# A change to a kernel

A Trainium2 kernel in raw Bass. Each change is traced through the code before it is run; then its result is given, and at the end why.

## The inputs

The reference program's inputs, by name, type and shape:

~~~text
x: int32 [8, 512]
L0_tok_W: float32 [8000, 192]
L0_attn_time_decay: float32 [192]
L0_attn_time_first: float32 [192]
L0_attn_time_mix_k: float32 [1, 1, 192]
L0_attn_time_mix_v: float32 [1, 1, 192]
L0_attn_time_mix_r: float32 [1, 1, 192]
L0_attn_Wk: float32 [192, 192]
L0_attn_Wv: float32 [192, 192]
L0_attn_Wr: float32 [192, 192]
L0_attn_Wo: float32 [192, 192]
L0_ffn_w_router: float32 [4, 192]
L0_ffn_gamma1: float32 [192]
L0_ffn_beta1: float32 [192]
L0_ffn_w1: float32 [1344, 192]
L0_ffn_b1: float32 [1344]
L0_ffn_w2: float32 [384, 960]
L0_ffn_b2: float32 [384]
L1_attn_ln1_w: float32 [192]
L1_attn_ln1_b: float32 [192]
L1_attn_ln2_w: float32 [192]
L1_attn_ln2_b: float32 [192]
L1_attn_in_proj_w: float32 [902, 192]
L1_attn_conv_w: float32 [512, 4]
L1_attn_conv_b: float32 [512]
L1_attn_dt_bias: float32 [6]
L1_attn_A_log: float32 [6]
L1_attn_D_skip: float32 [6]
L1_attn_ssm_norm_w: float32 [384]
L1_attn_out_proj_w: float32 [192, 384]
L1_attn_fc1_w: float32 [768, 192]
L1_attn_fc2_w: float32 [192, 384]
L1_ffn_Wr: float32 [192, 8]
L1_ffn_w1: float32 [8, 192, 768]
L1_ffn_w3: float32 [8, 192, 768]
L1_ffn_w2: float32 [8, 768, 192]
L1_ffn_s1: float32 [192, 768]
L1_ffn_s3: float32 [192, 768]
L1_ffn_s2: float32 [768, 192]
~~~

## The kernel

This version passes the check below. Parts that the changes do not touch are left out, as marked.

~~~python
from contextlib import ExitStack, contextmanager
import concourse.bass as bass
from concourse import mybir
ALU = mybir.AluOpType
ACT = mybir.ActivationFunctionType
F32 = mybir.dt.float32
BF16 = mybir.dt.bfloat16
I32 = mybir.dt.int32
AX_X = mybir.AxisListType.X
P = 128
C = 192
CH = C // 2
B, T = 8, 512
N = B * T
NB = N // P
J = T // P
U = 2
TURNS = B // U
VOCAB = 8000
NEG_HUGE = -1e38
DMA = 16
def need(eng, sem, t, per_turn, k, ago=0):
# ... lines 23 to 42 stand in the diff
    def pool_dma_sem(self, name):
        return self.whole.enter_context(self.nc.semaphore(name))
    def sems(self, names):
        return [self.sem(n) for n in names.split()]
def tile_maker(nc, ctx):
    def sb(name, shape, dt=F32):
        return ctx.enter_context(nc.sbuf_tensor(name, shape, dt))
    return sb
def psum_maker(nc, ctx):
    def ps(name, shape, dt=F32):
        return ctx.enter_context(nc.psum_tensor(name, shape, dt))
    return ps
def bc(ap, n):
    return ap.unsqueeze(len(ap.shape)).broadcast_to([*ap.shape, n])
def setup_constants(kit):
    nc = kit.nc
    sb = tile_maker(nc, kit.ctx)
    kit.h = sb("h", [P, NB, C])
    kit.ident = sb("ident", [P, P])
    kit.ident16 = sb("ident16", [P, P], BF16)
    kit.minus_half = sb("minus_half", [P, 8])
    kit.passed = kit.pool_dma_sem("passed")
    made = kit.sem("const_made")
    with nc.Block() as block:
        @block.gpsimd
        def _(pool):
            pool.memset(kit.ident[:, :], 0.0).then_inc(made, 1)
            pool.memset(kit.ident16[:, :], 0.0).then_inc(made, 1)
            pool.memset(kit.minus_half[:, :], -0.5).then_inc(made, 1)
            pool.wait_ge(made, 3)
            for m in (kit.ident, kit.ident16):
                pool.affine_select(out=m[:, :], in_=m[:, :], compare_op=ALU.not_equal, fill=1.0, base=0,
                                   pattern=[[-1, P]], channel_multiplier=1).then_inc(made, 1)
            pool.wait_ge(made, 5)
def ln_stats(dve, src, stats, mv, var_eps, eps):
# ... lines 78 to 83 left out
    return dve.tensor_scalar(var_eps[:, :], mv[:, :, 1], float(eps), None, ALU.add)
# ... lines 85 to 88 left out
        last = dve.tensor_scalar(out[:, j, :], src[:, j, :], mv[:, j, 0:1], rstd[:, j:j + 1],
                                 ALU.subtract, ALU.mult)
# ... lines 91 to 124 left out
def embed_and_route(kit, a, x1, bands, dealt, moe, work, spare):
    nc = kit.nc
    R = B * EXPERTS0
    with kit.phase() as ctx:
        sb, ps = tile_maker(nc, ctx), psum_maker(nc, ctx)
        tokens = sb("tokens", [P, NB], I32)
# ... lines 131 to 133 left out
        row_of = sb("row_of", [P, NB], I32)
# ... lines 135 to 161 left out
        bits = sb("bits", [P, 1], I32)
        cand = sb("b_cand", [P, 3], I32)
        next3 = sb("b_next3", [P, 3], I32)
        three = sb("b_three", [P, QUARTS, 3], I32)
        add = sb("b_add", [P, 1], I32)
# ... lines 167 to 180 left out
        ones, same, before = (away[:, 0, i * P:(i + 1) * P] for i in range(3))
# ... lines 182 to 186 left out
        (small_in, w_loaded, rows_ready, folded, zeroed, cleared, var_ready, rstd_ready, xn_ready, w_psum, w_read,
         met, gaps_ready, exps_ready, z_ready, out_psum, h_done, x1_ready, den_ready, logit_psum, logit_read) = kit.sems(
# ... lines 189 to 191 left out
        three_set, repeat_set, same_psum, same_ready, before_ready, counted, total_ready, ranked, offset_ready = kit.sems(
            "b_three_set b_repeat_set b_same_psum b_same_ready b_before_ready b_counted b_total_ready b_ranked b_offset_ready")
        shifted, exp_ready, probs_ready, score_psum, taken_ready, taken_psum = kit.sems(
            "b_shifted b_exp_ready b_probs_ready b_score_psum b_taken_ready b_taken_psum")
        moe_in, y_var, y_rstd, y_norm, y_scaled = kit.sems("a_moe_in a_y_var a_y_rstd a_y_norm a_y_scaled")
        rows_in = [kit.pool_dma_sem(f"a_rows_in{n}") for n in range(PAIRSEQ)]
        order = front_order()
        place = {key: n for n, key in enumerate(order)}
        block = ctx.enter_context(nc.Block())
        @block.sync
        def _(sp):
            sp.dma_start(tokens[:, :], a["x"]).then_inc(rows_ready, 16)
            for dst, src in ((decay[:, :], a["decay"]), (first[:, :], a["first"]), (mix[:, 0, :, :], a["mix"]),
                             (w_router[:, :, :], a["w_router"])):
                sp.dma_start(dst, src).then_inc(small_in, 16)
            sp.dma_start(w_raw, a["wkvr"]).then_inc(w_loaded, 16)
            sp.dma_start(wo[:, :, :], a["wo"]).then_inc(small_in, 16)
            sp.wait_ge(zeroed, 1)
            for p in range(PAIRSEQ):
                sp.wait_ge(rows_in[p], 2 * J * 16)
            for e in range(E8):
                sp.dma_start(dealt[e * CAP:(e + 1) * CAP, :].rearrange("(p r) c -> p (r c)", p=P), zeros)\
                  .then_inc(cleared, 16)
            for dst, src in ((moe.gamma[:, :], a["gamma1"].broadcast_to([P, C])),
                             (moe.beta[:, :], a["beta1"].broadcast_to([P, C])),
                             (moe.b2[:, :, :], a["b2"].broadcast_to([P, 2, C])),
                             (moe.w2_mlp[:, :, :], a["w2_mlp"][:, :, 0, :]), (moe.w2_other[:, :, :], a["w2_mlp"][:, :, 1, :]),
                             (moe.w2_att[:, :, :, :], a["w2_att"]), (moe.w1[:, :, :], a["w1"])):
                sp.dma_start(dst, src).then_inc(moe_in, 16)
            sp.wait_ge(cleared, 16 * E8)
        @block.gpsimd
        def _(pool):
            def gather(p):
                for b in range(2 * J * p, 2 * J * (p + 1)):
                    pool.indirect_dma_start(
                        out=kit.h[:, b, :], out_offset=None, in_=a["emb"],
                        in_offset=bass.IndirectOffsetOnAxis(ap=row_of[:, b:b + 1], axis=0)
                    ).then_inc(rows_in[p], 16)
            def roots(n):
                for i in range(n, n + 2):
                    pool.wait_ge(var_ready, i + 1)
                    ln_rstd(kit, pool, rstd[:, i % 2, :], var_eps[:, i % 2, :]).then_inc(rstd_ready, 1)
            pool.wait_ge(rows_ready, 17)
            kit.apart(pool)
            gather(0)
            pool.wait_ge(rows_in[0], 2 * J * 16)
            roots(0)
            kit.apart(pool)
            gather(1)
            pool.wait_ge(rows_in[1], 2 * J * 16)
            roots(2)
            kit.apart(pool)
            gather(2)
            roots(4)
            kit.apart(pool)
            gather(3)
            for n in range(6, 4 * PAIRSEQ - 2, 2):
                roots(n)
            pool.wait_ge(y_var, 1)
            ln_rstd(kit, pool, moe.rstd, moe.var_eps).then_inc(y_rstd, 1)
            roots(4 * PAIRSEQ - 2)
            for q in range(QUARTS):
                for n in range(3):
                    last = pool.memset(three[:, q, n:n + 1], (n + 1) << (TOP_BIT - 1 - 2 * q))
            last.then_inc(three_set, 1)
            pool.wait_ge(moe_in, 7 * 16)
            pool.wait_ge(y_norm, 1)
            pool.wait_ge(same_ready, 1)
            pool.affine_select(out=before, in_=same, compare_op=ALU.is_gt, fill=0.0, base=0,
                               pattern=[[1, P]], channel_multiplier=-1).then_inc(before_ready, 1)
            y = moe.y[:, :, 0:C]
            pool.tensor_tensor(y, y, moe.gamma[:, :].unsqueeze(1).broadcast_to([P, J, C]), ALU.mult).then_inc(y_scaled, 1)
            pool.tensor_tensor(moe.w2_mlp[:, :, :], moe.w2_mlp[:, :, :], moe.w2_other[:, :, :], ALU.add)
            pool.wait_ge(y_scaled, 1)
            pool.tensor_tensor(y, y, moe.beta[:, :].unsqueeze(1).broadcast_to([P, J, C]), ALU.add)
            pool.tensor_tensor(moe.w2_att[:, :, 0, :], moe.w2_att[:, :, 0, :], moe.w2_att[:, :, 1, :], ALU.add)
            pool.tensor_tensor(moe.b2[:, 0, :], moe.b2[:, 0, :], moe.b2[:, 1, :], ALU.add)
        @block.vector
        def _(dve):
# ... lines 271 to 356 left out
            dve.tensor_scalar(in_vocab[:, :], tok_f[:, :], float(VOCAB), None, ALU.is_lt)
            dve.tensor_scalar(tok_f[:, :], tok_f[:, :], 0.0, float(VOCAB), ALU.max, ALU.min)
            dve.drain()
            dve.tensor_tensor(in_vocab[:, :], in_vocab[:, :], tok_tmp[:, :], ALU.mult)
            dve.tensor_scalar(tok_f[:, :], tok_f[:, :], -float(VOCAB), None, ALU.add)
# ... lines 362 to 364 left out
            dve.tensor_scalar(row_of[:, :], tok_f[:, :], float(VOCAB), None, ALU.add).then_inc(rows_ready, 1)
# ... lines 366 to 433 left out
            def two_bits(q):
                dve.wait_ge(total_ready, q + 1)
                dve.tensor_scalar(reach[:, :], ps_k[:, 4:7], float(CAP0), 0.0, ALU.is_ge, ALU.add, accum_out=above[:, :])
                dve.drain()
                dve.tensor_scalar(add[:, :], above[:, :], float(1 << (TOP_BIT - 1 - 2 * q)), None, ALU.mult)
# ... lines 439 to 452 left out
            dve.tensor_scalar(room[:, :], ps_k[:, 0:1], -1.0, float(CAP0), ALU.mult, ALU.add)
# ... lines 454 to 471 left out
        @block.tensor
        def _(pe):
# ... lines 474 to 590 left out
        @block.scalar
        def _(act):
# ... lines 593 to 679 left out
def work_order(by_end=False):
    order = [("y", 0, c) for c in range(2)] + [("qk", 0, g) for g in range(G3)]
    for t in range(B + 1):
# ... lines 683 to 685 left out
        if prev:
            order.append(("at", t - 1, 2))
# ... lines 688 to 694 left out
        order.append(("mlp", t, 5))
# ... lines 696 to 705 left out
        order.append(("mx", t, 2))
        if ahead:
            order += [("v", t + 1, j) for j in range(3)]
        order.append(("at", t, 1))
# ... lines 710 to 714 left out
def moe_attention_ffn(kit, a, x1, bands, moe, ssm, spread):
    nc = kit.nc
    with kit.phase() as ctx:
        sb, ps = tile_maker(nc, ctx), psum_maker(nc, ctx)
# ... lines 719 to 740 left out
        (next_in, next_var, next_root, x_added, var_ready, rstd_ready, yn_ready, y_ready, qk_split, w_psum, w_by_act,
         w_by_dve, m_psum, m_read, mx_ready, mxT_ready, s_psum, e_ready, av_done, a_read, out_psum, o_read, h_done) = kit.sems(
# ... lines 743 to 746 left out
        parts_out = [kit.sem(f"c_parts_out{g}") for g in range(G3)]
        stack_in = [kit.sem(f"c_stack_in{g}") for g in range(G3)]
        order = work_order()
        place = {key: n for n, key in enumerate(order)}
        filled = {key: sum(k[0] != "out" for k in order[:n + 1]) for n, key in enumerate(order)}
        ended = work_order(by_end=True)
        by_act = {key: sum(map(read_by_act, ended[:n + 1])) for n, key in enumerate(ended)}
        by_dve = {key: n + 1 - by_act[key] for n, key in enumerate(ended)}
        block = ctx.enter_context(nc.Block())
        def bank(key):
            return ps_w[:, place[key] % BANKS, :]
        def reads(key):
            return (w_by_act, by_act[key]) if read_by_act(key) else (w_by_dve, by_dve[key])
        @block.sync
        def _(sp):
# ... lines 762 to 767 stand in the diff
                    sp.wait_ge(stack_in[g], t * STACK_LOADS * 16)
                sp.dma_start(spread[g], parts[:, g, :, :]).then_inc(parts_out[g], 16)
            def stacks_from_scratch(t, g):
                heads, q_at, k_at = slice(4 * g, 4 * g + 4), spread[g, 0:P // 2], spread[g, P // 2:P]
                sp.wait_ge(parts_out[g], t * 16 + 16)
                if t > 0:
                    sp.wait_ge(s_psum, (t - 1) * NS + (g + 1) * GS)
                for s in range(3):
                    for at in QUERY_SLOTS[s]:
                        sp.dma_start(qT[at * HD:(at + 1) * HD, heads, :],
                                     q_at[:, s, :].rearrange("(i d) n -> d i n", d=HD)).then_inc(stack_in[g], 16)
                    for at in KEY_SLOTS[s]:
                        sp.dma_start(kT[at * HD:(at + 1) * HD, heads, :],
                                     k_at[:, s, :].rearrange("(i d) n -> d i n", d=HD)).then_inc(stack_in[g], 16)
            def maxima_to_queries(t, g):
# ... lines 783 to 806 left out
        @block.gpsimd
        def _(pool):
            def finish_y(t):
                blocks = slice(t * J, (t + 1) * J)
                if t > 0:
                    pool.wait_ge(var_ready, t)
                    ln_rstd(kit, pool, rstd[:, :], var_eps[:, :]).then_inc(rstd_ready, 1)
                    pool.wait_ge(yn_ready, t)
                    pool.tensor_tensor(y[:, :, 0:C], y[:, :, 0:C], gamma[:, :].unsqueeze(1).broadcast_to([P, J, C]), ALU.mult)
                    pool.drain()
                    pool.tensor_tensor(y[:, :, 0:C], y[:, :, 0:C], beta[:, :].unsqueeze(1).broadcast_to([P, J, C]), ALU.add)
                    pool.drain()
                for n, (lo, hi) in enumerate(BANDS):
                    pool.tensor_tensor(y[:, :, lo:hi], y[:, :, lo:hi], bc(bands[:, 0, blocks, n], hi - lo), ALU.mult)
                pool.tensor_copy(y[:, :, C], bands[:, 0, blocks, 0]).then_inc(y_ready, 1)
            def finish_h(t):
                blocks = slice(t * J, (t + 1) * J)
                pool.tensor_tensor(kit.h[:, blocks, :], kit.h[:, blocks, :], x1[:, blocks, :], ALU.add)
                pool.wait_ge(o_read, 2 * t + 2)
                for n, (lo, hi) in enumerate(BANDS):
                    pool.tensor_tensor(o[:, :, lo:hi], o[:, :, lo:hi], bc(bands[:, 1, blocks, n], hi - lo), ALU.mult)
                pool.drain()
                pool.tensor_tensor(kit.h[:, blocks, :], kit.h[:, blocks, :], o[:, :, :], ALU.add).then_inc(h_done, 1)
            finish_y(0)
            finish_y(1)
            for t in range(B):
                if t + 2 < B:
                    finish_y(t + 2)
                if t > 0:
                    finish_h(t - 1)
            last = kit.h[:, (B - 1) * J:B * J, :]
            pool.tensor_tensor(last, last, x1[:, (B - 1) * J:B * J, :], ALU.add).then_inc(x_added, 1)
            pool.wait_ge(next_var, 1)
            ssm.norm_roots(kit, pool).then_inc(next_root, 1)
        @block.vector
        def _(dve):
# ... lines 843 to 879 left out
            def place_maxima(t, g):
# ... lines 881 to 886 left out
                dve.sem_inc(mxT_ready, 1)
# ... lines 888 to 898 left out
            def o_copy(t, k):
# ... lines 900 to 906 left out
                dve.sem_inc(o_read, 1)
# ... lines 908 to 987 left out
        @block.tensor
        def _(pe):
# ... lines 990 to 1088 left out
            def between(t):
                first = iter(range(LEAD, LEAD + BETWEEN))
                def row_maxima(count):
                    for _ in range(count):
# ... lines 1093 to 1165 left out
        @block.scalar
        def _(act):
# ... lines 1168 to 1221 left out
KD = DI // P
# ... lines 1223 to 1230 left out
        last, first = t >= 0, t + 1 < B
# ... lines 1232 to 1294 left out
def state_space_block(kit, a, ssm):
    nc = kit.nc
    with kit.phase() as ctx:
        sb, ps = tile_maker(nc, ctx), psum_maker(nc, ctx)
        R = J * NH
# ... lines 1300 to 1307 left out
        past = sb("past", [P, P])
# ... lines 1309 to 1331 left out
        whole = sb("whole", [P, J, KD])
# ... lines 1333 to 1354 left out
        (loaded, made, sel_ready, tables, picks, a_exp, w_scaled, w_psum, y_psum, c_moved, v1_ready, r1_ready, y_ready, abs_ready, e_ready, u_ready,
         l_ready, log_ready, parts_ready, conv_ready, conv_done, spread_ready, mt_ready, rest_ready, state_ready,
         yy_ready, totals_ready, decays_ready, ms_ready, rms_ready, v2_ready, r2_ready, y2_ready) = kit.sems(
# ... lines 1358 to 1360 left out
        by_act = {k: kit.sem(f"d_{k}_by_act") for k in "y x z row ec cb bt sq y2 g".split()}
        by_dve = {k: kit.sem(f"d_{k}_by_dve") for k in "dt sums xt new out a o".split()}
        per_seq = dict(y=2, dt=1, x=4, z=3, sums=1, row=6, ec=3, xt=4, bt=1, cb=1, new=3, sq=4, out=2, y2=2, g=3, a=3, o=2)
        order = ssm_order()
        place = {key: n for n, key in enumerate(order)}
        LOADS = 5
        block = ctx.enter_context(nc.Block())
        def bank(key):
            return ps_w[:, place[key] % SHARES, :]
        def count(k, t, i):
            return t * per_seq[k] + i + 1
        def by_head(x):
            return x.rearrange("p (h d) -> p h d", h=NH)
        @block.sync
        def _(sp):
# ... lines 1376 to 1381 stand in the diff
                    sp.wait_ge(w_psum, place["cb", t - 1, 0] + 1)
                    sp.wait_ge(spread_ready, (J - 1) * t)
                sp.dma_start(c_twice[0:DS, :], conv[DS:P, t % 2, 3, :]).then_inc(c_moved, 16)
                sp.dma_start(c_twice[DS:P, :], conv[DS:P, t % 2, 3, :]).then_inc(c_moved, 16)
        @block.gpsimd
        def _(pool):
            def rstd_1(t):
                pool.wait_ge(v1_ready, t)
                ssm.norm_roots(kit, pool).then_inc(r1_ready, 1)
            def make():
                pool.memset(ones[:, :], 1.0).then_inc(made, 1)
                pool.memset(after16[:, :, :], 0.0).then_inc(made, 1)
                pool.wait_ge(made, 2)
                pool.affine_select(out=upto[:, :], in_=ones[:, :], compare_op=ALU.is_ge, fill=0.0, base=0,
                                   pattern=[[1, P]], channel_multiplier=-1).then_inc(made, 1)
                pool.affine_select(out=past[:, :], in_=ones[:, :], compare_op=ALU.is_ge, fill=0.0, base=-1,
                                   pattern=[[-1, P]], channel_multiplier=1).then_inc(made, 1)
                pool.affine_select(out=after16[:, :, :], in_=after16[:, :, :], compare_op=ALU.is_ge, fill=LOWEST_LOG,
                                   base=0, pattern=[[0, 4], [1, P]], channel_multiplier=-1).then_inc(made, 1)
            def turn(t):
                ends, begins = t >= 0, t + 1 < B
                if ends:
                    pool.wait_ge(ms_ready, t + 1)
                    pool.tensor_tensor(rms[:, :], ms[:, :], kit.minus_half[:, 0:J], ALU.pow).then_inc(rms_ready, 1)
                    pool.wait_ge(v2_ready, t + 1)
                    pool.tensor_tensor(rstd2[:, :], var2[:, :], kit.minus_half[:, 0:J], ALU.pow).then_inc(r2_ready, 1)
                if begins:
                    u = t + 1
                    pool.wait_ge(decays_ready, u + 1)
                    for j in range(J):
                        if j == 2 and 0 <= t < B - 2:
                            rstd_1(t + 2)
                        pool.wait_ge(by_dve["xt"], count("xt", u, j))
                        pool.tensor_tensor(by_head(dtx_rest[:, j]), by_head(dtx[:, j]), bc(to_end[:, j, :], HP),
                                           ALU.mult).then_inc(rest_ready, 1)
            rstd_1(1)
            make()
            for t in range(-1, B):
                turn(t)
        @block.vector
        def _(dve):
# ... lines 1423 to 1505 left out
            def carry(t, j):
# ... lines 1507 to 1511 left out
                else:
                    dve.wait_ge(decays_ready, t + 1)
                    dve.tensor_tensor(state[:, j], state[:, j - 1], bc(whole[:, j, :], HP), ALU.mult)
# ... lines 1515 to 1517 left out
                dve.sem_inc(state_ready, 1)
# ... lines 1519 to 1633 left out
        @block.tensor
        def _(pe):
# ... lines 1636 to 1683 left out
            def running_sums(t):
# ... lines 1685 to 1691 left out
                pe.matmul(bank(key)[:, R:2 * R], past[:, :], flat, start=True, stop=True)
# ... lines 1693 to 1849 left out
        @block.scalar
        def _(act):
# ... lines 1852 to 1884 left out
            def decay(t):
# ... lines 1886 to 1889 left out
                for i in range(2):
                    here = slice(i * DS, (i + 1) * DS)
                    act.activation(whole[here], totals[here, 0].rearrange("p j (m i) -> p j m i", m=KD)[:, :, :, i], ACT.Exp)
# ... lines 1893 to 1969 left out
IT = INNER // P
CAP = 1280
SLOTS = E8 * CAP
NOWHERE = float(1 << 20)
# ... lines 1974 to 1980 left out
CB = 2
CT = CB * P
CHUNKS = CAP // CT
TILES = E8 * CHUNKS
IP = IT // 2
FR = IT + 2
def past(eng, sem, n):
    if n > 0:
        eng.wait_ge(sem, n)
def experts_tower(kit, a, dealt, out, out_rows):
    nc = kit.nc
    with kit.phase() as ctx:
        sb, ps = tile_maker(nc, ctx), psum_maker(nc, ctx)
# ... lines 1994 to 2005 left out
        tag = sb("r_tag", [P, NB], I32)
        weight = sb("weight", [P, 2, NB])
        slot = sb("slot", [P, 2, NB], I32)
# ... lines 2009 to 2022 left out
        before = sb("before", [P, P])
        hotT = sb("hotT", [E8, P])
        first_i = sb("first_i", [E8, 1], I32)
        first_f = sb("first_f", [E8, 1])
        first_slot = sb("first_slot", [P, 1])
        bits = sb("r_bits", [P, 1], I32)
        cand = sb("r_cand", [P, 3], I32)
        next3 = sb("r_next3", [P, 3], I32)
        three = sb("r_three", [P, QUARTS, 3], I32)
        add = sb("r_add", [P, 1], I32)
        above = sb("r_above", [P, 1])
        reach = sb("r_reach", [P, 3])
        count3 = sb("r_count3", [P, 3])
        count = sb("r_count", [P, 1])
        room = sb("r_room", [P, 1])
        offset = sb("r_offset", [P, 2])
        w13e = sb("m_w13", [P, 2, 3, INNER])
        w2e = sb("m_w2", [P, 2, IT, C])
        xe = sb("m_x", [P, 2, CB, CX])
        xeT = sb("m_xT", [P, 2, 2, CT])
        w_of = sb("m_w_of", [P, 2, CB])
        row_of = sb("m_row_of", [P, 2, CB], I32)
        o = sb("m_o", [P, 2, CB, C])
        ps_ts = ps("e_ps_ts", [P, 2, T])
        ps_g = ps("e_ps_g", [P, 2, T])
        ps_u = ps("e_ps_u", [P, 2, T])
        ps_o = ps("e_ps_o", [P, 2, T])
        ps_t = ps_ts[:, 0, :].rearrange("p (c n) -> p c n", c=2)
        ps_l = ps_ts[:, 1, 0:B * J * E8]
        ps_r = ps_ts[:, 1, 0:2 * P].rearrange("p (a b) -> p a b", a=2)
        ps_k = ps_ts[:, 1, 2 * P:2 * P + 8]
        ps_c = ps_o[:, 1, 0:P + 1]
        fe = f[:, :, :].rearrange("p m n -> p (m n)")[:, 0:2 * IT * CT].rearrange("p (k m n) -> p k m n", k=2, m=IT)
        gate_e = gate[:, :, :].rearrange("p b (k n) -> p b k n", k=2)
        ps_te = ps_ts[:, 0, :].rearrange("p (c n) -> p c n", c=2)
        ps_ge = [bank.rearrange("p (k n) -> p k n", k=2) for bank in (ps_g[:, 0, :], ps_g[:, 1, :], ps_ts[:, 1, :])]
        ps_ue = [bank.rearrange("p (k n) -> p k n", k=2) for bank in (ps_u[:, 0, :], ps_u[:, 1, :], ps_o[:, 1, :])]
        ps_oe = ps_o[:, 0, :].rearrange("p (r n) -> p r n", r=CB)
        wr_in, s_in, var_ready, rstd_ready, xn_ready, dup_ready, xT_psum, xT_ready, logit_psum = kit.sems(
            "e_wr_in e_s_in e_var_ready e_rstd_ready e_xn_ready e_dup_ready e_xT_psum e_xT_ready e_logit_psum")
        g_psum, g_ready, u_psum, f_ready, o_psum, h_done, out_set = kit.sems(
            "e_g_psum e_g_ready e_u_psum e_f_ready e_o_psum e_h_done e_out_set")
        made, made_f, same_psum, same_ready, before_ready, shifted, exp_ready = kit.sems(
            "r_made r_made_f r_same_psum r_same_ready r_before_ready r_shifted r_exp_ready")
# ... lines 2067 to 2078 stand in the diff
            def load_expert(e):
                for dst, src in ((w13e, a["w13e"]), (w2e, a["w2e"])):
                    sp.dma_start(dst[:, e % 2], src[e]).then_inc(w_in[e % 2], 16)
            sp.dma_start(wr[:, :, :], a["wr"]).then_inc(wr_in, 16)
            for dst, src in ((s13[:, :, :], a["s13"]), (s2[:, :, :], a["s2"])):
# ... lines 2084 to 2089 stand in the diff
                sp.dma_start(xe[:, n % 2, :, 0:CD], rows).then_inc(x_in[n % 2], 16)
                sp.dma_start(xe[:, n % 2, :, CD:CX], rows[:, :, TAGS + P:CD]).then_inc(x_in[n % 2], 16)
            load_rows(0)
            for s in range(B):
                blocks = slice(s * J, (s + 1) * J)
                sp.wait_ge(h_done, s + 1)
                sp.dma_start(out[:, blocks, :], kit.h[:, blocks, :]).then_inc(out_set, 16)
            for n in range(1, TILES):
                e, k = n // CHUNKS, n % CHUNKS
                past(sp, xeT_psum, n - 1)
                past(sp, meta_ready, n - 1)
                load_rows(n)
# ... lines 2102 to 2107 stand in the diff
                pool.wait_ge(var_ready, s + 1)
                past(pool, xn_ready, s - 1)
                ln_rstd(kit, pool, rstd[:, s % 2, :], var_eps[:, s % 2, :]).then_inc(rstd_ready, 1)
            root(0)
            pool.memset(hotT[:, :], 0.0).then_inc(made, 1)
            for e in range(E8):
                pool.memset(order[:, e:e + 1], float(E8 - e))
            root(1)
            pool.wait_ge(made, 1)
            pool.affine_select(out=hotT[:, :].rearrange("e (b f) -> e b f", f=E8),
                               in_=hotT[:, :].rearrange("e (b f) -> e b f", f=E8), compare_op=ALU.not_equal,
                               fill=1.0, base=0, pattern=[[0, LO], [-1, E8]], channel_multiplier=1)
            pool.memset(ones[:, :], 1.0)
            pool.iota(first_i[:, :], pattern=[[0, 1]], base=-1, channel_multiplier=CAP).then_inc(made, 1)
            root(2)
# ... lines 2123 to 2129 left out
            pool.iota(tag[:, :], pattern=[[-P, NB]], base=N, channel_multiplier=-1).then_inc(made, 1)
# ... lines 2131 to 2139 left out
            pool.wait_ge(dup_ready, B)
            pool.wait_ge(slot_ready, 1)
            kit.apart(pool)
            for k in range(2):
                if k == 1:
                    pool.tensor_copy(x1[:, :, 0], weight[:, 1, :]).then_inc(w1_ready, 1)
                    pool.wait_ge(w1_ready, 1)
                    kit.apart(pool)
                for b in range(NB):
                    pool.indirect_dma_start(
                        out=dealt, out_offset=bass.IndirectOffsetOnAxis(ap=slot[:, k, b:b + 1], axis=0),
                        in_=x1[:, b, 0:CD], in_offset=None, bounds_check=SLOTS - 1, oob_is_err=False
                    ).then_inc(scattered, 16)
                    if (b + 1) % 8 == 0:
                        pool.wait_ge(scattered, (k * NB + b + 1) * 16)
            pool.wait_ge(scattered, 2 * NB * 16)
            def meta(n):
                pool.wait_ge(x_in[n % 2], (n // 2 + 1) * 32)
                past(pool, oe_ready, n - 1)
                pool.tensor_copy(w_of[:, n % 2, :], xe[:, n % 2, :, 0])
                pool.tensor_scalar(row_of[:, n % 2, :], xe[:, n % 2, :, 1], -1.0, float(N), ALU.mult, ALU.add)\
                    .then_inc(meta_ready, 1)
            meta(0)
            for n in range(TILES):
                if n + 1 < TILES:
                    meta(n + 1)
# ... lines 2166 to 2180 stand in the diff
                dve.drain()
                ln_stats(dve, kit.h[:, s * J:(s + 1) * J, :], stats[:, s % 2], mv[:, s % 2], var_eps[:, s % 2], 1e-5)\
                    .then_inc(var_ready, 1)
            def norm_apply(s):
                dve.wait_ge(rstd_ready, s + 1)
                ln_apply(dve, x1[:, s * J:(s + 1) * J, TAGS:CD], kit.h[:, s * J:(s + 1) * J, :], mv[:, s % 2],
                         rstd[:, s % 2]).then_inc(xn_ready, 1)
            def hidden(q):
                s, m = q // IT, q % IT
                dve.wait_ge(g_ready, q + 1)
                dve.wait_ge(u_psum, q + 1)
                if m >= 2:
                    past(dve, o_psum, s)
                dve.tensor_tensor(f[:, q % FR, :], ps_u[:, q % 2, :], gate[:, q % 2, :], ALU.mult).then_inc(f_ready, 1)
            def residual(s):
# ... lines 2196 to 2279 left out
            def two_bits(q):
                dve.wait_ge(total_ready, q + 1)
                dve.tensor_scalar(reach[:, :], ps_k[:, 4:7], float(CAP), 0.0, ALU.is_ge, ALU.add, accum_out=above[:, :])
                dve.drain()
                dve.tensor_scalar(add[:, :], above[:, :], float(1 << (TOP_BIT - 1 - 2 * q)), None, ALU.mult)
# ... lines 2285 to 2314 left out
            dve.tensor_scalar(room[:, :], ps_k[:, 1:2], -1.0, float(CAP), ALU.mult, ALU.add)
# ... lines 2316 to 2334 left out
            dve.drain()
            for k, m8 in enumerate((mark8, score)):
                dve.tensor_reduce(slot_f[:, k, :], m8[:, :, :], AX_X, ALU.add)
            dve.drain()
            dve.tensor_copy(slot[:, :, :], slot_f[:, :, :]).then_inc(slot_ready, 1)
            for q in range(22, B * IT):
                if q % IT == 2:
                    residual(q // IT - 1)
                hidden(q)
            residual(B - 1)
            def times_gate(n, i):
                q = n * IP + i
                if i == 0:
                    past(dve, oe_psum, n - 1)
                dve.wait_ge(ge_ready, q + 1)
                dve.wait_ge(ue_psum, q + 1)
# ... lines 2351 to 2362 stand in the diff
                    times_gate(n, i)
                if n > 0:
                    weighted(n - 1)
            weighted(TILES - 1)
        @block.tensor
        def _(pe):
            def turned(s, half):
                pe.wait_ge(dup_ready, s + 1)
                past(pe, xT_ready, 2 * s + half)
                for r in range(2):
                    b = s * J + half * 2 + r
                    pe.transpose(ps_t[:, 0, r * P:(r + 1) * P], x1[:, b, TAGS:TAGS + P], kit.ident[:, :])
                    last = pe.transpose(ps_t[:, 1, r * P:(r + 1) * P], x1[:, b, TAGS + P:CX], kit.ident[:, :])
                last.then_inc(xT_psum, 1)
            def router(s):
# ... lines 2378 to 2383 left out
            def main(q):
                s, here = q // IT, slice(q % IT * P, (q % IT + 1) * P)
                past(pe, g_ready, q - 1)
                pe.matmul(ps_g[:, q % 2, :], s13[:, 0, here], xT[:, s, 0, :], start=True, stop=False)
                past(pe, f_ready, q - 1)
# ... lines 2389 to 2398 left out
            def pair_from_rest(q):
                s, here = q // IT, slice(q % IT * P, (q % IT + 1) * P)
                past(pe, g_ready, q - 1)
                past(pe, f_ready, q - 1)
# ... lines 2403 to 2416 left out
            def outputs_free(s):
                pe.wait_ge(f_ready, (s + 1) * IT)
                past(pe, h_done, s)
# ... lines 2420 to 2496 left out
            def turned_rows(n):
                pe.wait_ge(x_in[n % 2], (n // 2 + 1) * 32)
                past(pe, xeT_ready, n)
                for r in range(CB):
                    pe.transpose(ps_te[:, 0, r * P:(r + 1) * P], xe[:, n % 2, r, TAGS:TAGS + P], kit.ident[:, :])
                    last = pe.transpose(ps_te[:, 1, r * P:(r + 1) * P], xe[:, n % 2, r, TAGS + P:CX], kit.ident[:, :])
                last.then_inc(xeT_psum, 1)
            def part(m):
                return slice(m * P, (m + 1) * P)
            def row_halves(n):
                u, b = n // CHUNKS % 2, n % 2
                if n % CHUNKS == 0:
                    pe.wait_ge(w_in[u], (n // CHUNKS // 2 + 1) * 32)
                pe.wait_ge(xeT_ready, n + 1)
                past(pe, ge_ready, n * IP)
                past(pe, fe_ready, n * IP)
                for m in range(IT):
                    i, k = m // 2, m % 2
                    pe.matmul(ps_ge[i][:, k, :], w13e[0:HALF, u, 2, part(m)], xeT[0:HALF, b, 1, :],
                              start=k == 0, stop=False, skip_group_check=True)
                    pe.matmul(ps_ue[i][:, k, :], w13e[HALF:P, u, 2, part(m)], xeT[HALF:P, b, 1, :],
                              start=k == 0, stop=False, skip_group_check=True)
            def whole_rows(n, i):
                u, b = n // CHUNKS % 2, n % 2
                for dst, w, done in ((ps_ge[i], 0, ge_psum), (ps_ue[i], 1, ue_psum)):
                    for k in range(2):
                        last = pe.matmul(dst[:, k, :], w13e[:, u, w, part(2 * i + k)], xeT[:, b, 0, :], start=False,
                                         stop=k == 1, skip_group_check=True)
                    last.then_inc(done, 1)
            def outputs(n):
                u, b = n // CHUNKS % 2, n % 2
                pe.wait_ge(fe_ready, (n + 1) * IP)
                past(pe, oe_ready, n)
                for r in range(CB):
# ... lines 2531 to 2536 stand in the diff
                output(B - 1, j)
            turned_rows(0)
            pe.wait_ge(h_done, B)
            for n in range(TILES):
                row_halves(n)
                for i in range(IP):
                    whole_rows(n, i)
                if n + 1 < TILES:
                    turned_rows(n + 1)
                if n > 0:
                    outputs(n - 1)
            outputs(TILES - 1)
        @block.scalar
        def _(act):
            def widened(s):
                blocks = slice(s * J, (s + 1) * J)
                act.wait_ge(xn_ready, s + 1)
                act.activation(x1[:, blocks, CD:CX], x1[:, blocks, TAGS + P:CD], ACT.Copy).then_inc(dup_ready, 1)
            def x_copy(s, half):
                act.wait_ge(xT_psum, 2 * s + half + 1)
                act.activation(xT[:, s, :, half * 2 * P:(half + 1) * 2 * P], ps_t, ACT.Copy).then_inc(xT_ready, 1)
            def gated(q):
                act.wait_ge(g_psum, q + 1)
                past(act, f_ready, q - 1)
                act.activation(gate[:, q % 2, :], ps_g[:, q % 2, :], ACT.Silu).then_inc(g_ready, 1)
            widened(0)
            x_copy(0, 0)
            x_copy(0, 1)
            for q in range(7):
                widened(q + 1)
                x_copy(q + 1, 0)
                gated(q)
                x_copy(q + 1, 1)
            gated(7)
            act.wait_ge(shifted, 1)
            act.activation(probs[:, :, :], probs[:, :, :], ACT.Exp).then_inc(exp_ready, 1)
            for q in range(8, B * IT):
                gated(q)
            def rows_copy(n):
                act.wait_ge(xeT_psum, n + 1)
                act.activation(xeT[:, n % 2], ps_te, ACT.Copy).then_inc(xeT_ready, 1)
            def gated_pair(n, i):
                q = n * IP + i
                act.wait_ge(ge_psum, q + 1)
                if q < 2:
                    act.wait_ge(f_ready, B * IT)
                past(act, fe_ready, q - 1)
                act.activation(gate_e[:, q % 2], ps_ge[i], ACT.Silu).then_inc(ge_ready, 1)
            rows_copy(0)
            for n in range(TILES):
                for i in range(IP):
                    gated_pair(n, i)
                if n + 1 < TILES:
                    rows_copy(n + 1)
def store_output(kit, out):
    nc = kit.nc
    stored = kit.sem("stored")
    with nc.Block() as block:
        @block.sync
        def _(sp):
            sp.dma_start(out, kit.h[:, :, :]).then_inc(stored, 16)
            sp.wait_ge(stored, 16)
PHASES = 4
def lm_tower(nc, a, out_rows):
    out = out_rows.rearrange("(b p) c -> p b c", p=P)
    dealt = nc.dram_tensor("dealt", (SLOTS, CD), F32, kind="Internal").ap()
    spread = nc.dram_tensor("spread", (G3, P, 3, T), BF16, kind="Internal").ap()
    with ExitStack() as ctx:
        kit = Kit(nc, ctx)
        setup_constants(kit)
        if PHASES > 1:
            ssm = SsmInputs(tile_maker(nc, ctx))
            with ExitStack() as layer:
                sb = tile_maker(nc, layer)
                x1 = sb("x1", [P, NB, C])
                bands = sb("bands", [P, 2, NB, EXPERTS0])
                moe = MoeInputs(sb)
                embed_and_route(kit, a, x1, bands, dealt, moe, ssm.xm, ssm.w_in)
                moe_attention_ffn(kit, a, x1, bands, moe, ssm, spread)
        if PHASES > 2:
# ... lines 2617 to 2622 stand in the diff
    import numpy as np
    def rows(w):
        w = np.asarray(w)
        return np.ascontiguousarray(w.reshape(2, CH, w.shape[1]).transpose(1, 0, 2))
    def pair(w):
        w = np.asarray(w)
        return np.ascontiguousarray(np.concatenate([w, w]).reshape(3, P, *w.shape[1:]).swapaxes(0, 1))
    def halves(w):
        w = np.asarray(w)
        return np.ascontiguousarray(np.stack([w[0:P], np.concatenate([w[P:C], w[P:C]])], axis=1))
    def gate_up(w, u):
        w, u = np.asarray(w), np.asarray(u)
        both = np.concatenate([w[..., P:C, :], u[..., P:C, :]], axis=-2)
        return np.stack([w[..., 0:P, :], u[..., 0:P, :], both], axis=-2)
    w1 = np.zeros((CH + 1, 2, MLP + 3 * C), np.float32)
# ... lines 2638 to 2643 left out
    return {
# ... lines 2645 to 2648 left out
        "mix": np.stack([pair(np.asarray(i[f"L0_attn_time_mix_{n}"]).reshape(-1))[:, [0, 2, 1]] for n in "kvr"], axis=2),
        "wkvr": np.stack([pair(np.asarray(i[f"L0_attn_W{n}"]).T)[:, [0, 2, 1]] for n in "kvr"], axis=2),
# ... lines 2651 to 2659 left out
        "ln12": np.stack([halves(i[f"L1_attn_{n}"]) for n in ("ln1_w", "ln1_b", "ln2_w", "ln2_b")], axis=1),
        "wz": halves(np.concatenate([in_proj[:, 0:DI], in_proj[:, DI + 4 * P:]], axis=1)),
# ... lines 2662 to 2674 left out
        "w2e": np.asarray(i["L1_ffn_w2"]).reshape(E8, IT, P, C).transpose(0, 2, 1, 3),
        "wf2": np.asarray(i["L1_attn_fc2_w"]).T.reshape(KD, P, C).transpose(1, 0, 2),
    }
def kernel(**inputs):
# ... lines 2679 to 2685 left out
    out = nc.dram_tensor("out", (N, C), F32, kind="ExternalOutput").ap()
# ... lines 2687 to 2689 left out
~~~

## The check

Each version is built for the chip and then run in the instruction-level simulator with its race detector on. The run must end, and the outputs must be finite and agree with the reference within bounds. A version can fail by a data race, a semaphore race, a deadlock, NaN or inf, wrong values, a read of memory that it has not written, or a refusal by the build. The simulator fills memory that was never written with NaN and refuses most reads of bytes that still belong to an earlier tile.

## Change 1, to the kernel above

~~~diff
--- before.py
+++ after.py
@@ -23,20 +23,23 @@
     eng.wait_ge(sem, t * per_turn + (U + k + 1 - ago))
 class Kit:
     def __init__(self, nc, ctx):
-        self.nc, self.ctx, self.whole, self.used = nc, ctx, ctx, []
+        self.nc, self.ctx, self.whole = nc, ctx, ctx
+        self.used, self.used_ctx = [], ctx
+        self.ended, self.ended_ctx = [], ExitStack()
     @contextmanager
     def phase(self):
-        outer, self.used = self.ctx, []
+        outer = self.ctx
+        self.used, self.used_ctx = [], ExitStack()
         with ExitStack() as self.ctx:
             yield self.ctx
         self.ctx = outer
-        with self.nc.Block() as block:
-            @block.sync
-            def _(sp):
-                for x in self.used:
-                    sp.sem_clear(x)
+        self.ended_ctx.close()
+        self.ended, self.ended_ctx = self.used, self.used_ctx
+    def clear_ended(self, sp):
+        for x in self.ended:
+            sp.sem_clear(x)
     def sem(self, name):
-        self.used.append(self.ctx.enter_context(self.nc.semaphore(name)))
+        self.used.append(self.used_ctx.enter_context(self.nc.semaphore(name)))
         return self.used[-1]
     def apart(self, pool):
         pool.sem_inc(self.passed, 1)
@@ -762,6 +765,7 @@
             loads = ssm.loads(a)
             for dst, src in loads:
                 sp.dma_start(dst, src).then_inc(next_in, 16)
+            kit.clear_ended(sp)
             def parts_to_scratch(t, g):
                 sp.wait_ge(qk_split, t * G3 + g + 1)
                 if t > 0:
@@ -1376,6 +1380,7 @@
             for dst, src in ((d_skip[:, :], a["d_skip"]), (norm_w[:, :], a["norm_w"]), (w_out[:, :, :], a["w_out"]),
                              (wf1[:, :, :], a["wf1"]), (wf2[:, :, :], a["wf2"])):
                 sp.dma_start(dst, src).then_inc(loaded, 16)
+            kit.clear_ended(sp)
             for t in range(B):
                 sp.wait_ge(conv_done, 4 * t + 1)
                 if t > 0:
@@ -2067,12 +2072,13 @@
         score_ready, rows_psum, counted, total_ready, more_counted, more_total, slots_ready, slots_psum = kit.sems(
             "r_score_ready r_rows_psum r_counted r_total_ready r_more_counted r_more_total r_slots_ready r_slots_psum")
         slot_ready, w1_ready = kit.sems("r_slot_ready r_w1_ready")
+        routed_first, kit.used = kit.used, []
         scattered = kit.pool_dma_sem("s_scattered")
         w_in = [kit.sem(f"m_w_in{u}") for u in range(2)]
         x_in = [kit.sem(f"m_x_in{k}") for k in range(2)]
         stored = kit.pool_dma_sem("m_stored")
-        meta_ready, xeT_psum, xeT_ready, ge_psum, ge_ready, ue_psum, fe_ready, oe_psum, oe_ready, oe_free = kit.sems(
-            "m_meta_ready m_xT_psum m_xT_ready m_g_psum m_g_ready m_u_psum m_f_ready m_o_psum m_o_ready m_o_free")
+        meta_ready, xeT_psum, xeT_ready, ge_psum, ge_ready, ue_psum, fe_ready, oe_psum, oe_ready, oe_free, half_psum, half_ready = kit.sems(
+            "m_meta_ready m_xT_psum m_xT_ready m_g_psum m_g_ready m_u_psum m_f_ready m_o_psum m_o_ready m_o_free m_half_psum m_half_ready")
         block = ctx.enter_context(nc.Block())
         @block.sync
         def _(sp):
@@ -2084,6 +2090,7 @@
                 sp.dma_start(dst, src).then_inc(s_in, 16)
             for e in range(2):
                 load_expert(e)
+            kit.clear_ended(sp)
             sp.wait_ge(scattered, 2 * NB * 16)
             def load_rows(n):
                 rows = dealt[n * CT:(n + 1) * CT, :].rearrange("(b p) c -> p b c", p=P)
@@ -2102,6 +2109,9 @@
                 if k == 1 and 1 <= e < E8 - 1:
                     sp.wait_ge(oe_psum, e * CHUNKS)
                     load_expert(e + 1)
+            sp.wait_ge(ge_ready, (TILES - 1) * IP + 1)
+            for x in routed_first:
+                sp.sem_clear(x)
         @block.gpsimd
         def _(pool):
             def root(s):
@@ -2166,15 +2176,22 @@
                 if n == 0:
                     pool.wait_ge(out_set, B * 16)
                 pool.wait_ge(meta_ready, n + 1)
-                pool.wait_ge(oe_ready, n + 1)
+                if n > 0 and n % CHUNKS == 0:
+                    pool.wait_ge(stored, n * CB * 16)
                 kit.apart(pool)
                 for r in range(CB):
+                    if n == TILES - 1 and r == 0:
+                        pool.wait_ge(half_ready, 1)
+                    else:
+                        pool.wait_ge(oe_ready, n + 1)
                     pool.indirect_dma_start(
                         out=out_rows, out_offset=bass.IndirectOffsetOnAxis(ap=row_of[:, n % 2, r:r + 1], axis=0),
                         in_=o[:, n % 2, r, :], in_offset=None, bounds_check=N - 1, oob_is_err=False,
                         compute_op=ALU.add).then_inc(stored, 16)
-                pool.wait_ge(stored, (n + 1) * CB * 16)
-                pool.sem_inc(oe_free, 1)
+                if n > 0:
+                    pool.wait_ge(stored, n * CB * 16)
+                    pool.sem_inc(oe_free, 1)
+            pool.wait_ge(stored, TILES * CB * 16)
         @block.vector
         def _(dve):
             def norm_stats(s):
@@ -2351,12 +2368,18 @@
                 dve.tensor_tensor(fe[:, n % 2, 2 * i:2 * i + 2, :], ps_ue[i], gate_e[:, q % 2], ALU.mult)\
                    .then_inc(fe_ready, 1)
             def weighted(n):
-                dve.wait_ge(oe_psum, n + 1)
                 dve.wait_ge(meta_ready, n + 1)
                 past(dve, oe_free, n - 1)
                 for r in range(CB):
+                    halved = n == TILES - 1 and r == 0
+                    if halved:
+                        dve.wait_ge(half_psum, 1)
+                    else:
+                        dve.wait_ge(oe_psum, n + 1)
                     last = dve.tensor_scalar(o[:, n % 2, r, :], ps_oe[:, r, 0:C], w_of[:, n % 2, r:r + 1], None,
                                              ALU.mult)
+                    if halved:
+                        last.then_inc(half_ready, 1)
                 last.then_inc(oe_ready, 1)
             for n in range(TILES):
                 for i in range(IP):
@@ -2531,6 +2554,8 @@
                     for m in range(IT):
                         last = pe.matmul(ps_oe[:, r, 0:C], fe[:, b, m, r * P:(r + 1) * P], w2e[:, u, m, :],
                                          start=m == 0, stop=m == IT - 1)
+                    if n == TILES - 1 and r == 0:
+                        last.then_inc(half_psum, 1)
                 last.then_inc(oe_psum, 1)
             outputs_free(B - 1)
             for j in range(J):
@@ -2617,6 +2642,10 @@
             state_space_block(kit, a, ssm)
         if PHASES > 3:
             experts_tower(kit, a, dealt, out, out_rows)
+            with nc.Block() as block:
+                @block.sync
+                def _(sp):
+                    kit.clear_ended(sp)
         else:
             store_output(kit, out)
 def lay_out(i):
~~~

### Trace

1. The diff in order.
 - `Kit`: phase semaphores move to `used_ctx`. The clearing `Block` at phase end goes, `clear_ended` appears, and `ended_ctx.close()` frees the semaphores of the phase before.
 - Phases 2 and 3: `kit.clear_ended(sp)` after the first loads.
 - Tower: `routed_first` takes the early semaphores; `half_psum` and `half_ready` are new; `kit.clear_ended(sp)` follows the expert loads.
 - Sync tail: a wait on `ge_ready`, then clears of `routed_first`.
 - Pool store loop: `oe_ready` wait per `r`, a `stored` wait at each expert start, and the trailing `stored` wait lowered from `(n + 1) * CB * 16` to `n * CB * 16`, skipped for n=0. A final wait is added.
 - Vector `weighted`: waits per `r`, plus `half_ready`. Tensor `outputs`: `half_psum`.
 - `lm_tower`: a last clearing block.

2. Can a deferred clear meet a live use? Phase 1 has its own list and used_ctx. At its end, `ended` is that list. Phase 2 clears it inside its own block, after phase 1's block has ended, and new phase 2 names come from handles that are still distinct, because `ended_ctx.close()` runs only at the end of phase 2. The same holds for 2 into 3 and 3 into 4. The first phase closes an empty stack. `const_made` stays in the outer context and is no longer in any list, as before. Two phases' semaphores are alive together. Printed lists give roughly 50 for phase 3 and 50 for the tower, below the 256 on the core, of which some are reserved. This closes.

3. Does the middle clear of `routed_first` come after every use? With CAP=1280 and CT=256, CHUNKS=5 and TILES=40. Sync waits for `ge_ready` at 39*IP+1, the first pair of tile 39.
 - Scalar: its last wait on an early name is `f_ready` at q<2, long before.
 - Vector: `past(act, fe_ready, q - 1)` shows that `times_gate` has run well into tile 38, after `residual(B - 1)`.
 - Tensor: `pe.wait_ge(h_done, B)` precedes all tiles.
 - Pool: `out_set` is waited at n=0. `load_rows(39)` needs `meta_ready` at 38, so pool has done `meta(37)` in trip 36.
 - The increments of `out_set`, `h_done`, `dup_ready` and `slot_ready` are each met by a full-count wait. Some increments of the router names stand in omitted lines. Nothing printed leaves one open.

4. Half tile at the end: n=39, r=0. Tensor's last matmul of r=0 increments `half_psum`. Vector waits for 1 and reads `ps_oe[:, 0, 0:C]`, while tensor may be writing r=1. `ps_oe` is `ps_o[:, 0, :]` rearranged with r=2, so both rows lie in one 2 KiB bank. The Trainium skill's page on PSUM says that a TensorE write and a VectorE read at the same time on one bank and quadrant raise `PSUM_COLLISION`, disjoint columns included.
 So is r=1's matmul ordered after the r=0 read? The printed `outputs` loop shows no wait between r=0 and r=1: `for r in range(CB):` then `for m in range(IT):`, with `half_psum` raised after r=0's last matmul and `oe_psum` after r=1's. Vector reads as soon as `half_psum` is 1, while tensor continues with r=1's IT matmuls into the same bank. Nothing orders the two.
 The accesses are at disjoint bytes, so byte overlap does not catch this; bank sharing does.

5. Does any passing access share a bank this way? `weighted(n)` formerly waited for `oe_psum`, raised after both rows, and `outputs(n)` waits `past(pe, oe_ready, n)`, so the bank was never shared in time. The change removes that separation for tile 39 only. The row r=1 group opens with `start=m == 0`, which clears written bits over the bank, but r=0's group has ended and its data stays, so the values are right.

6. Store loop by hand. n=0: the DMAs for r=0,1 are issued (32 increments due) with no trailing wait. n=1: `meta(2)` runs first and writes `row_of[:, 0, :]`, whose old contents tile 0's DMAs take as indices. The old version had waited for `stored` at 32 before this. The waits in `meta(2)`, on `x_in[0]` and `past(pool, oe_ready, 1)`, tell nothing of the DMAs. Descriptors are generated on the Pool cores, so the index read may be over by then, but no printed wait says so.

7. n=1 continues: tile 1's two DMAs are issued, giving 64 increments due. Then `pool.wait_ge(stored, 32)`. Can other increments meet it? Each DMA spreads over 16 engines that finish independently, and the page on DMA warns that with two DMAs in flight on one semaphore, the later one's early completions can fill the count. Tile 0 may have delivered 28 and tile 1 four, and the wait passes. `oe_free` then becomes 1 and `weighted(2)` overwrites `o[:, 0]` while tile 0 may still be read. A middle trip, n=7, is alike: the wait is 224 with 256 due. At n=5, the expert-start wait is 160 with exactly 160 due, so that one is sound, as is the final wait at 1280.

8. The passing code never makes such a wait in the printed lines: `rows_in` has one semaphore per pair, `x_in` and `w_in` one per slot, and `scattered` is waited at its full issued count. So the partial wait on `stored` is new in kind.

9. Other points: accumulates of different chunks of one expert name different tokens, and the wait at n%5==0 keeps experts apart. `oe_free` reaches 38 by trip 38, enough for `weighted(39)`, which needs 38. `weighted(2)` needs 1, given in trip 1, which needs `oe_ready` at 2, given by `weighted(1)`. No cycle.

10. Ranking. The `stored` wait can be met by different increments on every run from tile 1 on, and is met long before tile 39. The bank sharing at tile 39 comes last. The `row_of` overwrite comes slightly earlier than the `stored` wait but depends on when indices are read. The forecast is a semaphore race on `stored`, with a data race as the next possibility.

Verdict before the run: it fails with a semaphore race (chance of passing: 14 in 100).

### Result

The version failed with a data race.

~~~text
RaceCondition: Single-core race (core 0)
WRITE(m_row_of) without proper synchronization with prior op READ(m_row_of) that updates m_stored to 16, but this WRITE only waited on m_stored >= 0 since its last clear or decrement (1 increments before that are not counted).
Prior Instruction I-13733 :  PL DMACopy out=[dt.float32@out_set:[[192, 4096], [1, 192]]] in=[dt.float32@m_o_set:[[768, 128], [1, 192]], dt.int32@m_row_of_set:[[4, 128], [1, 1]], R[Pool_val_4095_13731]] queue=qPoolDynamic mode=Copy oob_is_err=False cce_op=AluOpType.add single_packet=False ant_dge_precooked=False  update:S[m_stored]+=16
Current Instruction I-13741 :  PL TensorScalarPtr out=[dt.int32@m_row_of_set:[[4, 128], [1, 2]]] in=[dt.float32@m_x_set+1:[[1032, 128], [258, 2]], -1, 4096] op0=AluOpType.mult reverse0=False op1=AluOpType.add reverse1=False apply_transpose=False is_tensor_scalar_addr=False is_scalar_tensor_tensor=False is_tensor_tensor_scan=False negate_second_output=False  update:S[m_meta_ready]++1
  Fil
~~~

## Trying a fix

Step 6 found this fault. The READ is tile 0's r=0 store (I-13733) taking indices from `m_row_of`; the WRITE is the `tensor_scalar` of `meta(2)` (I-13741), with no wait on `m_stored` (>= 0) against the 16 due. Step 7's partial waits on `stored` are mended too.

~~~diff
--- before.py
+++ after.py
@@ -2077,5 +2077,5 @@
         w_in = [kit.sem(f"m_w_in{u}") for u in range(2)]
         x_in = [kit.sem(f"m_x_in{k}") for k in range(2)]
-        stored = kit.pool_dma_sem("m_stored")
+        stored = [kit.pool_dma_sem(f"m_stored{k}") for k in range(2)]
         meta_ready, xeT_psum, xeT_ready, ge_psum, ge_ready, ue_psum, fe_ready, oe_psum, oe_ready, oe_free, half_psum, half_ready = kit.sems(
             "m_meta_ready m_xT_psum m_xT_ready m_g_psum m_g_ready m_u_psum m_f_ready m_o_psum m_o_ready m_o_free m_half_psum m_half_ready")
@@ -2172,11 +2172,9 @@
             meta(0)
             for n in range(TILES):
-                if n + 1 < TILES:
-                    meta(n + 1)
                 if n == 0:
                     pool.wait_ge(out_set, B * 16)
                 pool.wait_ge(meta_ready, n + 1)
                 if n > 0 and n % CHUNKS == 0:
-                    pool.wait_ge(stored, n * CB * 16)
+                    pool.wait_ge(stored[(n - 1) % 2], (n + 1) // 2 * CB * 16)
                 kit.apart(pool)
                 for r in range(CB):
@@ -2188,9 +2186,11 @@
                         out=out_rows, out_offset=bass.IndirectOffsetOnAxis(ap=row_of[:, n % 2, r:r + 1], axis=0),
                         in_=o[:, n % 2, r, :], in_offset=None, bounds_check=N - 1, oob_is_err=False,
-                        compute_op=ALU.add).then_inc(stored, 16)
+                        compute_op=ALU.add).then_inc(stored[n % 2], 16)
                 if n > 0:
-                    pool.wait_ge(stored, n * CB * 16)
+                    pool.wait_ge(stored[(n - 1) % 2], (n + 1) // 2 * CB * 16)
                     pool.sem_inc(oe_free, 1)
-            pool.wait_ge(stored, TILES * CB * 16)
+                if n + 1 < TILES:
+                    meta(n + 1)
+            pool.wait_ge(stored[(TILES - 1) % 2], (TILES + 1) // 2 * CB * 16)
         @block.vector
         def _(dve):
~~~

`meta(n + 1)` now follows the full wait for tile n-1, and each parity semaphore has nothing uncounted in flight when it is waited on. Tile n's stores may still overlap tile n-1's. The later `meta` closes no cycle: `outputs(n - 1)` needs only `meta(n - 1)` through `load_rows(n + 1)`. Risks are the overlapping accumulates on `out_rows`, the early clears, and the shared bank of step 4, which stays as it is. Chance of passing: 72 in 100.

The patched version failed with a data race.

~~~text
PsumBankConflict: PSUM bank conflict (core 0): DVE READ(e_ps_o) and the earlier PE WRITE(e_ps_o) both use PSUM bank 6, partitions 0-31, and nothing orders them: the earlier instruction is PE instruction #6073 and engine DVE is only synchronized with PE instructions through #6067. Two engines may not access one 2048-byte PSUM bank within the same 32-partition quadrant at the same time, reads included and whether or not their bytes overlap (here partitions 0-127 on PE and 0-127 on DVE): the bank is one single-ported RAM per partition and the hardware does not arbitrate. On trn2 the NEFF runs to completion and NRT reports TRAINIUM_NC_ERROR_TYPE_PSUM_COLLISION (NRT_EXEC_COMPLETED_WITH_ERR, code 1004), a colliding read can return corrupted data and a colliding Activation or DVE write is mostly dropped; measured for every pairing of a PE write, an Activation read or write and a DVE read or write in one block, clean across quadrants and across banks. Order the two with a semaphore wait, or put them on different banks. (neuron-cc's scheduler fences such pairs, in a pass concourse does not ru
~~~

### A second try, on top of the first

The first fault is gone: the run reports no `m_row_of` race, and a second fault that it hid now shows, the one of step 4, which the first patch left in place. The message pairs a DVE read of `e_ps_o` with PE write #6073, while DVE is synchronized with PE only through #6067. With IT = 6, by the three pairs of `ps_ge`, this fits tile 39: #6067 ends r=0 and raises `half_psum`, and #6068 to #6073 are r=1. Both rows of `ps_oe` lie in `ps_o[:, 0, :]`, bank 6. The added `last.then_inc(half_psum, 1)` set this off. The repair has to give r=1 another bank, since a wait would undo the half. `ps_o[:, 1, :]` is free: its last reader, `times_gate(39, 2)`, is counted by the `fe_ready` wait in `outputs(39)`. The message is cut at its end.

~~~diff
--- before.py
+++ after.py
@@ -2064,4 +2064,6 @@
         ps_ue = [bank.rearrange("p (k n) -> p k n", k=2) for bank in (ps_u[:, 0, :], ps_u[:, 1, :], ps_o[:, 1, :])]
         ps_oe = ps_o[:, 0, :].rearrange("p (r n) -> p r n", r=CB)
+        def row_out(n, r):
+            return ps_o[:, 1, 0:C] if n == TILES - 1 and r == 1 else ps_oe[:, r, 0:C]
         wr_in, s_in, var_ready, rstd_ready, xn_ready, dup_ready, xT_psum, xT_ready, logit_psum = kit.sems(
             "e_wr_in e_s_in e_var_ready e_rstd_ready e_xn_ready e_dup_ready e_xT_psum e_xT_ready e_logit_psum")
@@ -2377,5 +2379,5 @@
                     else:
                         dve.wait_ge(oe_psum, n + 1)
-                    last = dve.tensor_scalar(o[:, n % 2, r, :], ps_oe[:, r, 0:C], w_of[:, n % 2, r:r + 1], None,
+                    last = dve.tensor_scalar(o[:, n % 2, r, :], row_out(n, r), w_of[:, n % 2, r:r + 1], None,
                                              ALU.mult)
                     if halved:
@@ -2553,5 +2555,5 @@
                 for r in range(CB):
                     for m in range(IT):
-                        last = pe.matmul(ps_oe[:, r, 0:C], fe[:, b, m, r * P:(r + 1) * P], w2e[:, u, m, :],
+                        last = pe.matmul(row_out(n, r), fe[:, b, m, r * P:(r + 1) * P], w2e[:, u, m, :],
                                          start=m == 0, stop=m == IT - 1)
                     if n == TILES - 1 and r == 0:
~~~

For tile 39, r=0 stays in the first bank of `ps_o` and r=1 goes to the second, so the DVE read after `half_psum` meets no PE write in its bank. The r=1 read waits for `oe_psum` at 40. No space is added, and nothing writes the second bank after `outputs(39)`. What remains open is the end: the clears of `routed_first`, whose uses partly stand in left-out lines, and the closing block. The run had already reached tile 39, which speaks for the stores. Chance of passing: 86 in 100.

The patched version passed the check.

The run confirms both repairs together in the check; the patched version was not run on a chip. It cures both faults and keeps the stores of two tiles in flight. It gives up preparing `row_of` for tile n+1 before tile n's `oe_ready` wait. No run tested the parity semaphores alone. "since a wait would undo the half" is false: a PE wait on `half_ready` before r=1 would still let the r=0 store start early.

## Why change 1 failed

By the first message, a DMA's index read stays open until its completion is waited for. The passing kernel's `pool.wait_ge(stored, (n + 1) * CB * 16)` closed it in every trip, ahead of the next `meta`.

The second fault falls under the PSUM page's rule: a bank is shared whether or not the bytes overlap. In the passing kernel `oe_psum`, raised only after both rows, and the `oe_ready` wait in `outputs` kept TensorE and VectorE apart.

Chip harm from the index overwrite is unclear. The Trainium skill's GPSIMD page says a core may start the next Pool instruction while others still work, but no run here shows when a DMA's indices are read on a chip.

The trace in hindsight. Step 6 reached the reported pair, then left it open: "the index read may be over by then, but no printed wait says so". Step 10 put it second because it "depends on when indices are read". That discount was an assumption. `meta(2)` stands before trip 1's DMAs and before the first partial `stored` wait, so the unordered write comes first in Pool's program order. Step 6 looked at one trip only; the same one-tile lag recurs in each later trip.

Step 4 was right as well, and the second run reported its bank sharing once the first fault was gone. Step 10 rightly placed it last in time. Step 5's "so the values are right" holds only as far as the written bits go: on a chip a colliding read can return wrong data. Step 7's fault, a wait on `stored` with two tiles' DMAs in flight, was reported by no run. The patched version lacks it, with one semaphore per parity, and no run shows it failing alone.

To carry over. When a DMA's completion wait is moved a tile later, recount the slots of every operand it reads, its index tile included, against the next writer. Rank an overwrite with no completion wait at the first trip where program order reaches it. Where the trace has found a second fault, mend it in the same patch.
